# A change to a kernel

A Trainium2 kernel in raw Bass. Each change is traced through the code before it is run; then its result is given, and at the end why.

## The kernel

This version passes the check below. Parts that the changes do not touch are left out, as marked.

~~~python
import numpy as np
import concourse.bass as bass
from concourse import mybir
from contextlib import ExitStack
F32 = mybir.dt.float32
F16 = mybir.dt.float16
F8 = mybir.dt.float8e4
I32 = mybir.dt.int32
U8 = mybir.dt.uint8
ALU = mybir.AluOpType
ACT = mybir.ActivationFunctionType
AX = mybir.AxisListType
P = 128
D = 64
NB = 8
N_NODES = 12500
N_EDGES = 200000
# ... lines 18 to 21 left out
GT = TILES // GROUPS
GC = GT * P
BANKS = 4
BC = GC // BANKS
LO = 2048.0
UC = 64
# ... lines 28 to 33 left out
XT = 7
BD = 5
UB = -(-UC // BD)
BLOCKS = UNITS * UB
BQ = -(-BLOCKS // P)
FAR = 1 << 14
W = 64
ET = 8
HT = ET // 2
EG = ET * P
EH = EG // 2
STEPS = 98
EGROUPS = 2 * STEPS
ETILES = EGROUPS * ET
EP = ETILES * P
# ... lines 49 to 52 left out
ROWS = -(-N_EDGES // P) + 1
# ... lines 54 to 56 left out
    def __init__(self, eng, sem, start=0):
        self.eng, self.sem, self.start, self.n = eng, sem, start, 0
# ... lines 59 to 69 left out
    ch(nc.vector.tensor_reduce(out=s1, in_=x, op=ALU.add, axis=AX.X))
    ch(nc.vector.tensor_scalar(mean, s1, -1.0 / D, None, ALU.mult))
    ch(nc.vector.tensor_tensor(xc, x, mean.unsqueeze(2).to_broadcast(wide), ALU.add))
    ch(nc.vector.scalar_tensor_tensor(out=sq, in0=xc, scalar=1.0 / D, in1=xc, op0=ALU.mult, op1=ALU.mult))
# ... lines 74 to 78 left out
def split(nc, ch, v, table, tmp):
    ch(nc.vector.tensor_copy(table[:, :, 0:D], v))
    ch(nc.vector.tensor_tensor(tmp, v, table[:, :, 0:D], ALU.subtract))
    return nc.vector.tensor_scalar(table[:, :, D:2 * D], tmp, LO, None, ALU.mult)
def build(nc, w, out):
    x = w["x"]
    A = nc.dram_tensor("counts", (A_BYTES,), U8, kind="Internal").ap()
# ... lines 86 to 95 stand in the diff
        T = {}
        T["x"] = sb("x_sb", [P, TILES, D], F32)
        T["ident"] = sb("ident", [P, P], F32)
        T["M"] = sb("M_sb", [P, 4, D], F32)
        T["iib1"] = sb("iib1", [P, D], F32)
        T["eps"] = sb("eps", [P, 1], F32)
        T["deg"] = sb("deg", [P, TILES], F32)
        T["iota_w"] = sb("iota_w", [P, P], F32)
        T["group_base"] = sb("group_base", [P, GROUPS], F32)
        with ExitStack() as edge:
            esb = lambda n, s, d: edge.enter_context(nc.sbuf_tensor(n, s, d))
# ... lines 107 to 109 left out
            T["lane"] = esb("lane", [P, BQ * P + UB], F16)
            T["iota_n"] = esb("iota_n", [P, TILES * BD], F16)
# ... lines 112 to 127 stand in the diff
        sem = lambda n: c.enter_context(nc.semaphore(n))
        x_sb, ident = T["x"], T["ident"]
# ... lines 130 to 134 left out
        dT = sb("dT", [P, ETILES], I32)
# ... lines 136 to 141 left out
        iota_i = sb("iota_i", [P, P + 1 + BQ], I32)
        parity = sb("parity", [P, 1], I32)
        iota_c = sb("iota_c", [P, TILES * BD], I32)
        iota_p = sb("iota_p", [P, 1], F32)
# ... lines 146 to 150 left out
        near, far = sb("near", [P, BQ, P], F32), sb("far", [P, BQ, P], F32)
# ... lines 152 to 155 left out
        uv = sb("uv", [P, GT, 2, 2, 2, D], F16)
# ... lines 157 to 161 left out
        pib2 = sb("pib2", [D + 1, D], F32)
        Cab = sb("Cab", [D + 1, 2 * D], F32)
# ... lines 164 to 173 stand in the diff
        rows = pairs.rearrange("(r n) -> r n", n=2 * P)
        records = pairs.rearrange("(r n) -> r n", n=2)
        blk = c.enter_context(nc.Block())
        @blk.sync
        def _(sp):
            sp.dma_start(dT[:, :], w["dstT"]).then_inc(S["dT"], 16)
            sp.dma_start(targets, w["dst_seq"][EG:2 * EG + EP + EG].rearrange("(p h e) -> p h e", h=4, e=EH)).then_inc(S["targets"], 16)
            for r, t in ((w["src_row"], sA), (w["dst_row"], dA)):
# ... lines 182 to 187 stand in the diff
            sp.wait_ge(S["zrow"], 1)
            sp.dma_start(Ud[NP:NP + W, :], T["id_lo"][0:W, :].bitcast(F16).unsqueeze(1).to_broadcast([W, 2, P])).then_inc(S["st"], 16)
            sp.wait_ge(S["local"], 1)
            sp.dma_start(dst_local.rearrange("(p h e) -> p h e", h=4, e=EH), local).then_inc(S["kept"], 16)
            with sp.Fori(0, GROUPS) as g:
                sp.wait_ge(S["low"], 4 * g + 4)
# ... lines 194 to 199 stand in the diff
            sp.dma_start(irregular, fault_row[:, :]).then_inc(S["st"], 16)
            sp.wait_ge(S["st"], 16 * (2 * GROUPS + 2))
        @blk.gpsimd
        def _(pool):
# ... lines 204 to 209 stand in the diff
            pool.wait_ge(S["id0"], 1)
            pool.affine_select(out=ident[:, :], in_=ident[:, :], compare_op=ALU.not_equal, fill=1.0,
                               base=0, pattern=[[-1, P]], channel_multiplier=1).then_inc(S["ident"], 1)
# ... lines 213 to 219 left out
        def _(act):
            loads = [(ppW1[:, :], w["pp_W1"]), (ppW2[:, :], w["pp_W2"]), (piW2[:, :], w["pi_W2"]), (iiW1[:, :], w["ii_W1"]),
                     (piW1T[:, 0, 0:D], w["pi_W1T"][:, 0:D]), (piW1T[:, 1, 0:D], w["pi_W1T"][:, D:2 * D]), (piW1T[:, 1, D:D + 1], w["pi_b1"]),
                     (W3T[:, :, :], w["pi_W3T"]), (ppb1[:, :], w["pp_b1"]), (ppb2[:, :], w["pp_b2"]),
                     (pib2[D:D + 1, :], w["pi_b2"].rearrange("d a -> a d")), (T["iib1"][:, :], w["ii_b1"].to_broadcast([P, D]))]
# ... lines 225 to 230 stand in the diff
            cols = [512, 512, 512, GC - 3 * 512]
            act.wait_ge(S["eps"], 1)
            with act.Fori(0, GROUPS) as g:
                act.wait_ge(S["var"], g + 1)
                nc.scalar.activation(small[:, 2, :], small[:, 2, :], ACT.Sqrt, bias=T["eps"][:, :]).then_inc(S["root"], 1)
# ... lines 236 to 252 left out
            for i in range(2 * BQ // 4):
                act.wait_ge(S["turned"], i + 1)
                to = T["cell"] if i < BQ // 4 else T["lane"]
# ... lines 256 to 258 left out
        def _(dve):
# ... lines 260 to 270 left out
            nc.vector.memset(T["bias_ones"][:, :], 0.0)
            nc.vector.memset(T["plan"][:, ETILES:ETILES + ET], 0)
# ... lines 273 to 279 stand in the diff
            ch(nc.vector.tensor_scalar(parity[:, :], iota_i[:, P:P + 1], 1, None, ALU.bitwise_and))
# ... lines 281 to 292 stand in the diff
            dve.wait_ge(S["local"], 1)
            nc.vector.tensor_copy(base_row[:, :], dT[0:1, :]).then_inc(S["base"], 1)
            dve.wait_ge(S["basebc"], 1)
# ... lines 296 to 302 left out
            base = samples[:, :].rearrange("p (g t) -> p g t", t=HT)[:, :, 0]
# ... lines 304 to 316 left out
            for s in range(1, REACH + 1):
                ch(nc.vector.tensor_tensor(t1[:, 0:near_by], t2[:, 0:near_by], t2[:, s:s + near_by], ALU.bitwise_xor))
                ch(nc.vector.scalar_tensor_tensor(out=pairs_seen[:, 0:near_by], in0=t1[:, 0:near_by], scalar=0.0, in1=pairs_seen[:, 0:near_by], op0=ALU.is_equal, op1=ALU.add))
# ... lines 320 to 325 stand in the diff
            ch(nc.vector.tensor_tensor(near[:, :, :], ends[:, :, :, 1], start_of, ALU.is_lt))
            ch(nc.vector.tensor_reduce(out=found[:, :], in_=near[:, :, :], op=ALU.add, axis=AX.X))
            nc.vector.scalar_tensor_tensor(out=at[:, :], in0=row_of[:, :], scalar=float(P), in1=found[:, :], op0=ALU.mult, op1=ALU.add).then_inc(S["rec_at"], 1)
            dve.wait_ge(S["wtsdone"], 1)
            nc.vector.tensor_tensor(Cab[D:D + 1, D:2 * D], Cab[D:D + 1, D:2 * D], pib2[D:D + 1, :], ALU.add).then_inc(S["cab"], 1)
# ... lines 331 to 336 left out
            ch(nc.vector.tensor_copy(T["bias_rows"][0:1, 0, :], T["iib1"][0:1, :]))
            ch(nc.vector.tensor_tensor(T["iib1"][0:1, :], T["iib1"][0:1, :], T["bias_rows"][0:1, 0, :], ALU.subtract))
            ch(nc.vector.tensor_scalar(T["bias_rows"][32:33, 0, :], T["iib1"][0:1, :], LO, None, ALU.mult))
            for i in range(0, 33, 32):
                ch(nc.vector.tensor_copy(T["bias_rows"][i:i + 1, 1:ET, :], T["bias_rows"][i:i + 1, 0, :].unsqueeze(1).to_broadcast([1, ET - 1, D])))
# ... lines 342 to 348 left out
                    nc.vector.tensor_tensor(rest[:, ks, :, :], v, uv[:, ks, :, 0, 0, :], ALU.subtract).then_inc(S["tb_lo"], 1)
# ... lines 350 to 352 left out
                    nc.vector.tensor_scalar(uv[:, ks, 1, 1, :, :], rest[:, ks, 1, :].unsqueeze(2).to_broadcast(twice), LO, None, ALU.mult).then_inc(S["low"], 1)
# ... lines 354 to 378 left out
        def _(pe):
            mm = nc.tensor.matmul
# ... lines 381 to 398 left out
                pe.sem_inc(S["passed"], 1)
# ... lines 400 to 406 left out
                    pe.sem_inc(S["passed"], 1)
# ... lines 408 to 410 left out
                    pe.sem_inc(S["passed"], 1)
# ... lines 412 to 415 left out
                        pe.sem_inc(S["passed"], 1)
# ... lines 417 to 429 left out
                last.then_inc(S["turned"], 1)
            pe.wait_ge(S["faults"], 1)
# ... lines 432 to 445 stand in the diff
        from_node = two(sb, "from_node", [P, EG], F16)
        to_node = two(sb, "to_node", [P, ET, W], F32)
        gathered = two(sb, "gathered", [P, ET, 2, 2 * D], F16)
        msg = two(sb, "msg", [P, ET, D + 1], F32)
        lane_hot = two(sb, "lane_hot", [P, UB, P], F16)
# ... lines 451 to 462 stand in the diff
        target = sb("target", [P, ET], I32)
# ... lines 464 to 471 stand in the diff
            with eng.If(flag < 1):
                regular(eng)
# ... lines 474 to 482 stand in the diff
        taken_out = lambda g, i: 2 + UB * g + (i + 1)
        @blk.sync
        def _(sp):
# ... lines 486 to 492 stand in the diff
                        sp.dma_start(window[q][:, h, :], Ud.rearrange("n (s d) -> (n s) d", s=2)[bass.ds(bases[h] * 2, 2 * W), :]).then_inc(S[f"placed{q}"], 16)
                    load_basis(sp, g, basis[q], S[f"loaded{q}"])
# ... lines 495 to 497 left out
                    sp.sem_inc(S["passed"], 1)
# ... lines 499 to 506 left out
                    keep(t, 1)
                load(2 * STEPS + 1, STEPS, 1)
# ... lines 509 to 520 stand in the diff
                    sp.sem_inc(S["passed"], 1)
                    at = messages[bass.ds(g * EG, EG), :].rearrange("(t p) d -> p t d", p=P)
                    sp.dma_start(at, msg[0][:, :, :]).then_inc(V["stored"], 16)
                sp.wait_ge(V["stored"], 16 * EGROUPS)
# ... lines 525 to 528 left out
                        sp.sem_inc(S["passed"], 1)
# ... lines 530 to 534 left out
        def _(pool):
# ... lines 536 to 545 left out
            def general(pool):
                with pool.Fori(0, EGROUPS) as g:
                    pool.wait_ge(V["u"], 2 * g)
                    pool.sem_inc(S["passed"], 1)
# ... lines 550 to 552 left out
                    pool.sem_inc(S["passed"], 1)
                    for end, nodes in enumerate((Us, Ud)):
                        for i in range(ET):
                            pool.indirect_dma_start(gathered[end][:, i, :, :].rearrange("p s d -> p (s d)"), None, nodes, bass.IndirectOffsetOnAxis(ap=ends[:, end, i:i + 1], axis=0)).then_inc(V["rows"], 16)
                pool.wait_ge(V["rows"], 32 * ET * EGROUPS)
            choose(pool, regular, general)
# ... lines 559 to 565 stand in the diff
                        if i == 0:
                            act.wait_ge(S[f"kept{q}"], 16 * t)
                        n = min(BD, UC - BD * i)
                        act.wait_ge(S["counted"], multiplied(g, i))
# ... lines 570 to 587 stand in the diff
            def regular(dve):
# ... lines 589 to 599 stand in the diff
                    nc.vector.tensor_scalar(from_node[q][:, :], dst_all[q][:, :], T["row_node"][:, :], T["row_scale"][:, :], ALU.is_equal, ALU.mult).then_inc(S[f"from{q}"], 1)
                def place_to(t, q):
# ... lines 602 to 624 stand in the diff
                        dve.wait_ge(S["summed"], g + 1)
                        dve.wait_ge(S["added"], 2 * g + h)
                        there = aggT[:, bass.ds(bases[h], W)]
                        nc.vector.tensor_tensor(there, there, ps_w[0:D + 1, h, :], ALU.add).then_inc(S["added"], 1)
                place_from(0, 0)
# ... lines 630 to 660 stand in the diff
                with dve.Fori(0, GROUPS) as group:
                    with dve.Fori(0, EGROUPS) as g:
                        n = group * EGROUPS + g
                        dve.wait_ge(V["back"], 32 * n + 32)
# ... lines 665 to 670 left out
                            nc.vector.tensor_scalar(hot[i % 2], places[:, :], place[:, i:i + 1], None, ALU.is_equal).then_inc(V["hot"], 1)
                    for b in range(BANKS):
                        dve.wait_ge(V["used"], ET * EGROUPS * (group + 1))
                        nc.vector.tensor_copy(aggT[:, bass.ds(group * GC + b * BC, BC)], banks[b][0:D + 1, 0:BC]).then_inc(V["taken"], 1)
            choose(dve, regular, general)
        @blk.tensor
        def _(pe):
            mm = nc.tensor.matmul
            def regular(pe):
                pe.wait_ge(S["init"], 1)
                pe.sem_inc(S["m_done"], 4)
                pe.sem_inc(S["counted"], UB)
                def count(g, q, blocks):
                    for i in blocks:
                        if i == 0:
                            pe.wait_ge(S["lanes"], g + 1)
                        pe.wait_ge(S["cells"], written(g, i))
                        pe.wait_ge(S["emptied"], taken_out(g, i) - 2)
                        pe.sem_inc(S["passed"], 1)
                        mm(ps_c[(UB * q + i) % 2][:, 0:TILES * BD], lane_hot[q][:, i, :], cell_hot[i][:, :], start=True, stop=True).then_inc(S["counted"], 1)
                def sum_half(q, n, before, h):
# ... lines 692 to 695 left out
                        pe.sem_inc(S["passed"], 1)
                    for i in range(HT * h, HT * h + HT):
                        last = mm(ps_w[0:D + 1, h, :], msg[q][:, i, :], to_node[q][:, i, :], start=(i % HT == 0), stop=(i % HT == HT - 1))
                    if h:
                        last.then_inc(S["summed"], 1)
                def join(t, q, h):
# ... lines 702 to 739 stand in the diff
            def general(pe):
                pe.wait_ge(V["dve"], 1)
# ... lines 742 to 762 stand in the diff
                    pe.wait_ge(V["back"], 32 * n + 32)
                    for i in range(ET):
                        pe.wait_ge(V["hot"], ET * n + i + 1)
                        pe.sem_inc(S["passed"], 1)
# ... lines 767 to 776 left out
def after_edges(nc, T, x, w):
    with ExitStack() as c:
        sb = lambda n, s, d: c.enter_context(nc.sbuf_tensor(n, s, d))
        sem = lambda n: c.enter_context(nc.semaphore(n))
# ... lines 781 to 784 left out
        S = {n: sem("f_" + n) for n in "w0 w x0 x used read passed".split()}
# ... lines 786 to 822 left out
def dense(nc, T, A_units, w, out, G):
    with ExitStack() as c:
        sb = lambda n, s, d: c.enter_context(nc.sbuf_tensor(n, s, d))
        sem = lambda n: c.enter_context(nc.semaphore(n))
        x_sb, ident, deg = T["x"], T["ident"], T["deg"]
# ... lines 828 to 844 left out
        S = {n: sem("d_" + n) for n in "w w0 wready deg1 deg2 dve var root input a_free staged tp tp_out sums agg_out post read hidden hidden_out passed".split()}
        a_in = [sem(f"d_a_in{i}") for i in range(SLOTS)]
        ends = sb("ends_d", [P, 2, XT], I32)
        place = sb("place_d", [P, XT], F32)
        places = sb("places_d", [P, GC], F16)
        rows = sb("rows_d", [P, XT, D], F32)
        ring_bytes = ring[:, :, :, :, :].rearrange("p s u k c -> p (s u k c)")
        hot = [ring_bytes[:, 2 * GC * i:2 * GC * (i + 1)].bitcast(F16) for i in range(XT)]
        V = {n: sem("g_" + n) for n in "table ends rows known gathered placed hot used".split()}
# ... lines 854 to 885 left out
                            sp.sem_inc(S["passed"], 1)
# ... lines 887 to 891 left out
                    sp.sem_inc(S["passed"], 1)
# ... lines 893 to 904 left out
                    pool.sem_inc(S["passed"], 1)
# ... lines 906 to 913 left out
                pool.sem_inc(S["passed"], 1)
                pool.dma_reset()
                pool.sem_clear(V["rows"])
                pool.sem_clear(V["ends"])
# ... lines 918 to 926 left out
                    pool.sem_inc(S["passed"], 1)
        @blk.scalar
        def _(act):
# ... lines 930 to 932 left out
            def root(n):
# ... lines 934 to 962 left out
        def _(dve):
# ... lines 964 to 969 left out
            nc.vector.tensor_scalar(IHL[D:P, :], ident[D:P, D:P], 1.0 / LO, None, ALU.mult).then_inc(S["w0"], 1)
# ... lines 971 to 986 left out
                dve.sem_inc(S["passed"], 1)
                ch(centre_and_scale(nc, ch, x_sb[:, at, :], xc[:, :, :], sq[:, :, :], small, to, S["var"], S["root"], n))
            for k in range(GT):
                nc.vector.tensor_scalar(places[:, k * P:(k + 1) * P], T["iota_w"][:, :], float(k * P), None, ALU.add).then_inc(V["placed"], 1)
# ... lines 991 to 999 left out
                        nc.vector.tensor_scalar(hot[i], places[:, :], place[:, i:i + 1], None, ALU.is_equal).then_inc(V["hot"], 1)
# ... lines 1001 to 1006 left out
                        dve.sem_inc(S["passed"], 1)
# ... lines 1008 to 1019 left out
            for n, kind in enumerate(KINDS):
                to = table[(n + 1) % 2]
# ... lines 1022 to 1066 left out
        def _(pe):
            mm = nc.tensor.matmul
# ... lines 1069 to 1074 left out
                pe.sem_inc(S["passed"], 1)
# ... lines 1076 to 1085 left out
                    pe.sem_inc(S["passed"], 1)
# ... lines 1087 to 1098 left out
                pe.sem_inc(S["passed"], 1)
# ... lines 1100 to 1109 left out
                pe.sem_inc(S["passed"], 1)
# ... lines 1111 to 1120 left out
                    pe.sem_inc(S["passed"], 1)
# ... lines 1122 to 1164 left out
                    pe.sem_inc(S["passed"], 1)
# ... lines 1166 to 1168 left out
    after = (P - 1) * SPAN + KW - N_EDGES
# ... lines 1170 to 1172 left out
def edge_pairs(src, dst):
    pad = ROWS * P - N_EDGES
    pairs = np.stack([np.concatenate([src, np.zeros(pad, np.int32)]), np.concatenate([dst, np.full(pad, FAR, np.int32)])], axis=1)
    return np.ascontiguousarray(pairs.reshape(-1)).astype(np.int32)
def lay_out(x, src, dst, edge_attr_8, **w):
    flat = np.ascontiguousarray
    pad = EP - N_EDGES
    src_row, dst_row = padded_edges(src, dst)
    tiles = lambda a, v: flat(np.concatenate([a, np.full(pad, v, np.int32)]).reshape(ETILES, P).T)
    return {
# ... lines 1183 to 1189 stand in the diff
        "pi_b1": w["L0_gnn_pi_b1"].reshape(D, 1), "pi_W2": w["L0_gnn_pi_W2"], "pi_b2": w["L0_gnn_pi_b2"].reshape(D, 1),
        "pi_W3T": flat(w["L0_gnn_pi_W3"].reshape(D, D, NB).transpose(1, 2, 0)),
# ... lines 1192 to 1207 left out
~~~

## The check

Each version is built for the chip and then run in the instruction-level simulator with its race detector on. The run must end, and the outputs must be finite and agree with the reference within bounds. A version can fail by a data race, a semaphore race, a deadlock, NaN or inf, wrong values, a read of memory that it has not written, or a refusal by the build. The simulator fills memory that was never written with NaN and refuses most reads of bytes that still belong to an earlier tile.

## Change 1, to the kernel above

~~~diff
--- before.py
+++ after.py
@@ -86,10 +86,11 @@
     Us = nc.dram_tensor("u_source", (NP, 4 * D), F16, kind="Internal").ap()
     Ud = nc.dram_tensor("u_target", (NP + W, 4 * D), F16, kind="Internal").ap()
     dst_local = nc.dram_tensor("dst_local", (EP + 2 * EG,), F16, kind="Internal").ap()
+    basis16 = nc.dram_tensor("basis_halves", (2 * NB, EP + 2 * EG), F16, kind="Internal").ap()
     messages = nc.dram_tensor("messages", (EP, D + 1), F32, kind="Internal").ap()
     rows16 = nc.dram_tensor("feature_rows", (NP, D), F32, kind="Internal").ap()
     irregular = nc.dram_tensor("irregular", (1, 1), I32, kind="Internal").ap()
-    G = {"messages": messages, "rows": rows16, "irregular": irregular, "src": w["srcT"], "dst": w["dstT"], "dst_local": dst_local}
+    G = {"messages": messages, "rows": rows16, "irregular": irregular, "src": w["srcT"], "dst": w["dstT"], "dst_local": dst_local, "basis16": basis16}
     A_units = A.rearrange("(u p k c) -> u p k c", u=UNITS, p=P, k=TILES)
     with ExitStack() as ctx:
         sb = lambda n, s, d: ctx.enter_context(nc.sbuf_tensor(n, s, d))
@@ -112,16 +113,17 @@
             T["id_hi"] = esb("id_hi", [P, P], F16)
             T["id_lo"] = esb("id_lo", [P, P], F16)
             T["bases"] = esb("bases", [1, 2 * EGROUPS + 6], I32)
+            T["pick"] = esb("pick", [2 * NB, 4, P], F16)
             T["row_node"] = esb("row_node", [P, 1], F32)
             T["row_scale"] = esb("row_scale", [P, 1], F32)
             T["bias_rows"] = esb("bias_rows", [33, ET, D], F16)
             T["bias_ones"] = esb("bias_ones", [33, P], F16)
-            prepare(nc, T, x, w, Us, Ud, dst_local, irregular)
+            prepare(nc, T, x, w, Us, Ud, dst_local, basis16, irregular)
             T["aggT"] = esb("aggT", [D + 1, NP + W], F32)
             edges(nc, T, A_units, Us, Ud, w, G)
             after_edges(nc, T, x, w)
         dense(nc, T, A_units, w, out, G)
-def prepare(nc, T, x, w, Us, Ud, dst_local, irregular):
+def prepare(nc, T, x, w, Us, Ud, dst_local, basis16, irregular):
     with ExitStack() as c:
         sb = lambda n, s, d: c.enter_context(nc.sbuf_tensor(n, s, d))
         ps = lambda n, s: c.enter_context(nc.psum_tensor(n, s, F32))
@@ -164,10 +166,19 @@
         DP = (EP + 2 * EG) // (4 * EH)
         targets = rec[0:DP, :, :].rearrange("p q n -> p (q n)")[:, 0:4 * EH].rearrange("p (h e) -> p h e", h=4)
         local = far[0:DP, :, :].rearrange("p q n -> p (q n)")[:, 0:2 * EH].bitcast(F16).rearrange("p (h e) -> p h e", h=4)
+        BP = 8
+        BW = NB * (EP + 2 * EG) // P // BP
+        early = uv[:, :, :, :, :, :].rearrange("p k s h t d -> p (k s h t d)").bitcast(F32)
+        bas = [early[:, i * BW:(i + 1) * BW] for i in range(2)]
+        bas16 = [sb("bas16", [P, 2, BW], F16)[:, :, :], near[:, :, :].rearrange("p q e -> p (q e)").bitcast(F16)[:, 0:2 * BW].rearrange("p (h n) -> p h n", h=2)]
+        pick_i = sb("pick_i", [2 * NB, 4, 2, D], I32)
+        pick_b, pick_s = sb("pick_b", [2 * NB, 1], F32), sb("pick_s", [2 * NB, 1], F32)
+        basis_rows = w["basisT"].rearrange("b (s n) -> (b s) n", s=P // NB)
+        half_rows = basis16.rearrange("(h b) (s n) -> h (b s) n", h=2, s=P // NB)
         psA = ps("psA", [P, 4, 512])
         psB = ps("psB", [P, 4, 512])
         S = {n: sem("p_" + n) for n in (
-            "x keys srcT dT targets local kept zrow w w0 iotas id0 ident dve wts wtsdone cab base basebc h_ready tp tp_ev z1 z1_ev z2 z2_ev tb tb_ev tb_lo low st xinit var root eps "
+            "x keys srcT dT bas0 bas1 bas_hi bas_rest bas_lo bas_out0 bas_out1 targets local kept zrow w w0 iotas id0 ident dve wts wtsdone cab base basebc h_ready tp tp_ev z1 z1_ev z2 z2_ev tb tb_ev tb_lo low st xinit var root eps "
             "chunk_at chunk rec_at rec cell lane turned turned_ev faults faultsum fault_out passed".split())}
         n_weights = 12
         pairs = w["pairs"]
@@ -182,6 +193,16 @@
                 lap = bass.AP(tensor=r.tensor, offset=r.offset, ap=[[SPAN, P], [1, KW]])
                 sp.dma_start(t[:, :], lap).then_inc(S["keys"], 16)
             sp.dma_start(x_sb[:, 0:TILES - 1, :], x[0:(TILES - 1) * P, :].rearrange("(k p) d -> p k d", p=P)).then_inc(S["x"], 16)
+            def basis_in(i):
+                sp.dma_start(bas[i % 2], basis_rows[:, i * BW:(i + 1) * BW]).then_inc(S[f"bas{i % 2}"], 16)
+            for i in range(2):
+                basis_in(i)
+            for i in range(BP):
+                sp.wait_ge(S["bas_lo"], i + 1)
+                for h in range(2):
+                    sp.dma_start(half_rows[h, :, i * BW:(i + 1) * BW], bas16[i % 2][:, h, :]).then_inc(S[f"bas_out{i % 2}"], 16)
+                if i + 2 < BP:
+                    basis_in(i + 2)
             sp.wait_ge(S["xinit"], 1)
             sp.dma_start(x_sb[0:TAIL, TILES - 1, :], x[(TILES - 1) * P:N_NODES, :]).then_inc(S["x"], 16)
             sp.dma_start(T["plan"][:, 0:ETILES], w["srcT"]).then_inc(S["srcT"], 16)
@@ -194,6 +215,8 @@
                 sp.dma_start(Us.rearrange("(k p) d -> p k d", p=P)[:, bass.ds(g * GT, GT), :], uv[:, :, 0, :, :, :].rearrange("p k s h d -> p k (s h d)")).then_inc(S["st"], 16)
                 sp.dma_start(Ud[0:NP, :].rearrange("(k p) d -> p k d", p=P)[:, bass.ds(g * GT, GT), :], uv[:, :, 1, :, :, :].rearrange("p k s h d -> p k (s h d)")).then_inc(S["st"], 16)
             sp.wait_ge(S["kept"], 16)
+            for i in range(2):
+                sp.wait_ge(S[f"bas_out{i}"], 16 * BP)
             sp.wait_ge(S["st"], 16 * (2 * GROUPS + 1))
             sp.wait_ge(S["srcT"], 16)
             sp.wait_ge(S["fault_out"], 1)
@@ -204,6 +227,7 @@
             nc.gpsimd.iota(iota_i[:, 0:P], pattern=[[1, P]], base=0, channel_multiplier=0).then_inc(S["iotas"], 1)
             nc.gpsimd.iota(iota_i[:, P:P + 1], pattern=[[0, 1]], base=0, channel_multiplier=1).then_inc(S["iotas"], 1)
             nc.gpsimd.iota(iota_i[:, P + 1:P + 1 + BQ], pattern=[[P, BQ]], base=0, channel_multiplier=1).then_inc(S["iotas"], 1)
+            nc.gpsimd.iota(pick_i[:, :, :, :], pattern=[[2, 4], [1, 2], [0, D]], base=0, channel_multiplier=0).then_inc(S["iotas"], 1)
             nc.gpsimd.iota(iota_c[:, :], pattern=[[1, TILES * BD]], base=0, channel_multiplier=0).then_inc(S["iotas"], 1)
             nc.gpsimd.memset(x_sb[:, TILES - 1, :], 0.0).then_inc(S["xinit"], 1)
             nc.gpsimd.memset(ident[:, :], 0.0).then_inc(S["id0"], 1)
@@ -225,6 +249,13 @@
             assert len(loads) == n_weights
             for t, a in loads:
                 act.dma_start(t, a).then_inc(S["w"], 16)
+            for i in range(BP):
+                act.wait_ge(S[f"bas{i % 2}"], 16 * (i // 2 + 1))
+                if i >= 2:
+                    act.wait_ge(S[f"bas_out{i % 2}"], 32 * (i // 2))
+                nc.scalar.copy(bas16[i % 2][:, 0, :], bas[i % 2]).then_inc(S["bas_hi"], 1)
+                act.wait_ge(S["bas_rest"], i + 1)
+                nc.scalar.activation(bas16[i % 2][:, 1, :], bas[i % 2], ACT.Copy, scale=LO).then_inc(S["bas_lo"], 1)
             act.wait_ge(S["wts"], 1)
             nc.scalar.copy(Cab[:, :], psA[0:D + 1, 0, 0:2 * D])
             nc.scalar.copy(T["M"][:, :, :], psA[:, 2, 0:4 * D].rearrange("p (c m) -> p c m", c=4)).then_inc(S["wtsdone"], 1)
@@ -273,7 +304,7 @@
             nc.vector.memset(T["lane"][:, BQ * P:BQ * P + UB], -1.0)
             nc.vector.memset(T["cell"][:, BQ * P:BQ * P + UB], -1.0)
             nc.vector.memset(faults[:, 6:7], 1.0)
-            dve.wait_ge(S["iotas"], 4)
+            dve.wait_ge(S["iotas"], 5)
             nc.vector.tensor_copy(T["iota_w"][:, :], iota_i[:, 0:P])
             nc.vector.tensor_copy(T["iota_n"][:, :], iota_c[:, :])
             nc.vector.tensor_copy(iota_p[:, :], iota_i[:, P:P + 1])
@@ -281,12 +312,20 @@
             ch(nc.vector.tensor_scalar(T["row_scale"][:, :], parity[:, :], 1.0 / LO - 1.0, 1.0, ALU.mult, ALU.add))
             ch(nc.vector.tensor_scalar(parity[:, :], iota_i[:, P:P + 1], 1, None, ALU.logical_shift_right))
             ch(nc.vector.tensor_copy(T["row_node"][:, :], parity[:, :]))
+            ch(nc.vector.tensor_scalar(parity[0:2 * NB, :], iota_i[0:2 * NB, P:P + 1], NB - 1, None, ALU.bitwise_and))
+            ch(nc.vector.tensor_copy(pick_b[:, :], parity[0:2 * NB, :]))
+            ch(nc.vector.tensor_scalar(pick_s[:, :], iota_p[0:2 * NB, :], NB - 0.5, 1.0 / LO - 1.0, ALU.is_gt, ALU.mult))
+            ch(nc.vector.tensor_scalar(pick_s[:, :], pick_s[:, :], 1.0, None, ALU.add))
+            nc.vector.tensor_scalar(T["pick"][:, :, :].rearrange("r k p -> r (k p)"), pick_i[:, :, :, :].rearrange("r k h d -> r (k h d)"), pick_b[:, :], pick_s[:, :], ALU.is_equal, ALU.mult)
             nc.vector.memset(T["bias_ones"][0:1, :], 1.0)
             nc.vector.memset(T["bias_ones"][32:33, :], 1.0 / LO)
             ch(nc.vector.tensor_copy(block_f[:, :], iota_i[:, P + 1:P + 1 + BQ]))
             ch(nc.vector.tensor_scalar(unit_i[:, :], block_f[:, :], 5042.0, None, ALU.mult))
             ch(nc.vector.tensor_scalar(unit_i[:, :], unit_i[:, :], 16, None, ALU.logical_shift_right))
             ch(nc.vector.scalar_tensor_tensor(out=first[:, :], in0=block_f[:, :], scalar=float(BD), in1=unit_i[:, :], op0=ALU.mult, op1=ALU.subtract))
+            for i in range(BP):
+                dve.wait_ge(S["bas_hi"], i + 1)
+                nc.vector.tensor_tensor(bas[i % 2], bas[i % 2], bas16[i % 2][:, 0, :], ALU.subtract).then_inc(S["bas_rest"], 1)
             dve.wait_ge(S["targets"], 16)
             nc.vector.tensor_tensor(local, targets, targets[:, :, 0].unsqueeze(2).to_broadcast([DP, 4, EH]), ALU.subtract).then_inc(S["local"], 1)
             dve.wait_ge(S["dT"], 16)
@@ -320,6 +359,7 @@
             ch(nc.vector.tensor_reduce(out=faults[:, 2:3], in_=pairs_seen[:, 0:near_by], op=ALU.add, axis=AX.X))
             ch(nc.vector.tensor_scalar(faults[:, 2:3], faults[:, 2:3], 8.5, None, ALU.is_gt))
             dve.wait_ge(S["chunk"], 16 * BQ)
+            dve.wait_ge(S["bas_out1"], 16 * BP)
             lines = [P, BQ, P]
             ends = rec[:, :, :].rearrange("p q (e h) -> p q e h", h=2)
             start_of = first[:, :].unsqueeze(2).to_broadcast(lines)
@@ -432,14 +472,15 @@
             pe.wait_ge(S["turned_ev"], 2 * BQ // 4)
             mm(psB[0:1, 3, 0:1], faults[:, 5:6], faults[:, 6:7], start=True, stop=True).then_inc(S["faultsum"], 1)
 def edges(nc, T, A_units, Us, Ud, w, G):
-    dst_seq, basisT = w["dst_seq"], w["basisT"]
+    dst_seq, basis16 = w["dst_seq"], G["basis16"]
     with ExitStack() as c:
         sb = lambda n, s, d: c.enter_context(nc.sbuf_tensor(n, s, d))
         ps = lambda n, s: c.enter_context(nc.psum_tensor(n, s, F32))
         sem = lambda n: c.enter_context(nc.semaphore(n))
         two = lambda f, n, *a: [f(f"{n}{q}", *a) for q in range(2)]
         spare = T["x"][:, :, :].rearrange("p k d -> p (k d)")
-        basis = [sb("basis", [P, 4, EG], F32), spare[:, 0:4 * EG].rearrange("p (b e) -> p b e", b=4)]
+        basis = two(sb, "basis", [2 * NB, EG], F16)
+        u = [sb(f"u{i}", [P, 512], F32) for i in range(4)]
         z = [sb(f"z{i}", [P, 4, 512], F32) for i in range(3)] + [spare[:, 4 * EG:4 * EG + 2048].rearrange("p (b e) -> p b e", b=4)]
         dst_all = two(sb, "dst_all", [P, EG], F16)
         window = two(sb, "window", [P, 2, 2 * D], F16)
@@ -451,12 +492,12 @@
         cell_hot = [sb(f"cell_hot{i}", [P, TILES * BD], F16) for i in range(UB)]
         unit = two(sb, "unit", [P, TILES, UC], F8)
         ps_u = two(ps, "ps_u", [P, 512])
-        ps_m = two(ps, "ps_m", [P, ET, D])
+        ps_b = two(ps, "ps_b", [P, 512])
+        ps_m = ps("ps_m", [P, ET, D])
         ps_w = ps("ps_w", [P, 2, W])
-        ps_iota = ps("ps_iota", [P, P])
         ps_c = two(ps, "ps_c", [P, 512])
         aggT = T["aggT"]
-        S = {n: sem("e_" + n) for n in ("init iota from0 from1 to0 to1 loaded0 loaded1 placed0 placed1 rows0 rows1 u0 u1 z_done m_done tanh0 tanh1 summed added "
+        S = {n: sem("e_" + n) for n in ("init from0 from1 to0 to1 loaded0 loaded1 placed0 placed1 rows0 rows1 u0 u1 u_out z_done m_done copied tanh0 tanh1 summed added "
                                         "lanes cells counted emptied kept0 kept1 passed").split()}
         messages = G["messages"]
         ends = sb("ends", [P, 2, ET], I32)
@@ -464,8 +505,8 @@
         place = sb("place", [P, ET], F32)
         places = spare[:, 0:GC]
         hot = [t[:, :, :].rearrange("p b e -> p (b e)")[:, 0:GC] for t in z[0:2]]
-        banks = [t[:, :] for t in ps_u] + [t[:, :, :].rearrange("p t d -> p (t d)") for t in ps_m]
-        V = {n: sem("v_" + n) for n in "dve basis ends rows u z m tanh stored back placed hot used taken".split()}
+        banks = [t[:, :] for t in (*ps_u, *ps_b)]
+        V = {n: sem("v_" + n) for n in "dve basis ends rows u u_out copied z m tanh stored back placed hot used taken".split()}
         blk = c.enter_context(nc.Block())
         def choose(eng, regular, general):
             flag = eng.value_load(G["irregular"], min_val=0, max_val=1)
@@ -474,9 +515,7 @@
             with eng.Else():
                 general(eng)
         def load_basis(eng, g, to, signal):
-            for h in range(2):
-                rows = basisT[bass.ds(2 * g + h, 1), :].to_broadcast([D, 4 * EG])
-                eng.dma_start(to[h * D:(h + 1) * D, :, :].rearrange("p b e -> p (b e)"), rows).then_inc(signal, 16)
+            eng.dma_start(to[:, :], basis16[:, bass.ds(g * EG, EG)]).then_inc(signal, 16)
         base_of = lambda eng, g, h: eng.value_load(T["bases"][0:1, bass.ds(2 * g + 2 + h, 1)], min_val=0, max_val=N_NODES)
         written = lambda g, i: UB * g + (i + 1)
         multiplied = lambda g, i: UB + UB * g + (i + 1)
@@ -486,7 +525,7 @@
             def regular(sp):
                 def load(g, t, q):
                     bases = [base_of(sp, g, h) for h in range(2)]
-                    sp.wait_ge(S["z_done"], 4 * t + 2 * q)
+                    sp.wait_ge(S["z_done"], 16 * t + 8 * q + 8)
                     sp.sem_inc(S["passed"], 1)
                     sp.dma_start(dst_all[q][:, :], G["dst_local"][bass.ds(g * EG, EG)].unsqueeze(0).to_broadcast([P, EG])).then_inc(S[f"placed{q}"], 16)
                     for h in range(2):
@@ -509,12 +548,12 @@
                 for q in range(2):
                     keep(STEPS - 1, q)
                 for q in range(2):
-                    sp.wait_ge(S[f"loaded{q}"], 32 * (STEPS + 1))
+                    sp.wait_ge(S[f"loaded{q}"], 16 * (STEPS + 1))
                     sp.wait_ge(S[f"placed{q}"], 48 * (STEPS + 1))
                     sp.wait_ge(S[f"kept{q}"], 16 * STEPS)
             def general(sp):
                 with sp.Fori(0, EGROUPS) as g:
-                    sp.wait_ge(V["z"], 2 * g)
+                    sp.wait_ge(V["z"], 8 * g)
                     sp.sem_inc(S["passed"], 1)
                     load_basis(sp, g, basis[0], V["basis"])
                     sp.wait_ge(V["tanh"], g + 1)
@@ -559,7 +598,13 @@
         @blk.scalar
         def _(act):
             def regular(act):
+                act.wait_ge(S["init"], 1)
                 act.sem_inc(S["emptied"], 2)
+                act.sem_inc(S["u_out"], 2)
+                def take_u(t, q, h):
+                    act.wait_ge(S[f"u{q}"], 2 * t + h + 1)
+                    act.wait_ge(S["z_done"], 16 * t + 8 * q + 4 * h + 4)
+                    nc.scalar.copy(u[2 * q + h][:, :], ps_u[h][:, :]).then_inc(S["u_out"], 1)
                 def empty(t, q, blocks):
                     g = 2 * t + q
                     for i in blocks:
@@ -570,18 +615,28 @@
                         act.sem_inc(S["passed"], 1)
                         got = ps_c[(UB * q + i) % 2][:, 0:TILES * BD].rearrange("p (k j) -> p k j", j=BD)
                         nc.scalar.copy(unit[q][:, :, BD * i:BD * i + n], got[:, :, 0:n], saturate=False).then_inc(S["emptied"], 1)
+                for h in range(2):
+                    take_u(0, 0, h)
                 with act.Fori(0, STEPS) as t:
                     for q in range(2):
-                        empty(t, q, range(0, UB - 1))
+                        following = (t, 1) if q == 0 else (t + 1, 0)
+                        for h in range(2):
+                            take_u(*following, h)
+                            empty(t, q, [h])
+                        empty(t, q, range(2, UB - 1))
                         act.wait_ge(S["m_done"], 4 + 4 * t + 2 * q + 2)
-                        nc.scalar.activation(msg[q][:, :, 0:D], ps_m[q][:, :, :], ACT.Tanh).then_inc(S[f"tanh{q}"], 1)
+                        nc.scalar.activation(msg[q][:, :, 0:D], ps_m[:, :, :], ACT.Tanh).then_inc(S[f"tanh{q}"], 1)
                         empty(t, q, [UB - 1])
             def general(act):
                 with act.Fori(0, EGROUPS) as g:
+                    for h in range(2):
+                        act.wait_ge(V["u"], 2 * g + h + 1)
+                        act.wait_ge(V["z"], 8 * g)
+                        nc.scalar.copy(u[h][:, :], ps_u[h][:, :]).then_inc(V["u_out"], 1)
                     act.wait_ge(V["m"], 2 * g + 2)
                     act.wait_ge(V["stored"], 16 * g)
                     act.sem_inc(S["passed"], 1)
-                    nc.scalar.activation(msg[0][:, :, 0:D], ps_m[0][:, :, :], ACT.Tanh).then_inc(V["tanh"], 1)
+                    nc.scalar.activation(msg[0][:, :, 0:D], ps_m[:, :, :], ACT.Tanh).then_inc(V["tanh"], 1)
             choose(act, regular, general)
         @blk.vector
         def _(dve):
@@ -589,11 +644,9 @@
                 nc.vector.memset(aggT[:, :], 0.0)
                 for q in range(2):
                     nc.vector.memset(msg[q][:, :, :], 1.0)
-                nc.vector.tensor_copy(ps_iota[:, :], T["iota_w"][:, :]).then_inc(S["iota"], 1)
                 nc.vector.memset(to_node[1][:, :, :], 0.0)
                 dve.sem_inc(S["init"], 1)
-                dve.sem_inc(S["z_done"], 2)
-                dve.wait_ge(S["iota"], 1)
+                dve.sem_inc(S["z_done"], 16)
                 def place_from(t, q):
                     dve.wait_ge(S[f"placed{q}"], 48 * t + 48)
                     dve.wait_ge(S[f"u{q}"], 2 * t)
@@ -602,23 +655,24 @@
                     g = 2 * t + q
                     dve.wait_ge(S["summed"], g)
                     places = T["dloc"][:, bass.ds(g * ET, ET)].unsqueeze(2).to_broadcast([P, ET, W])
-                    nc.vector.tensor_tensor(to_node[q][:, :, :], ps_iota[:, 0:W].unsqueeze(1).to_broadcast([P, ET, W]), places, ALU.is_equal).then_inc(S[f"to{q}"], 1)
+                    nc.vector.tensor_tensor(to_node[q][:, :, :], T["iota_w"][:, 0:W].unsqueeze(1).to_broadcast([P, ET, W]), places, ALU.is_equal).then_inc(S[f"to{q}"], 1)
                 def place_lanes(t, q):
                     g = 2 * t + q
                     dve.wait_ge(S["counted"], UB * g)
                     lanes = T["lane"][:, bass.ds(g * UB, UB)].unsqueeze(2).to_broadcast([P, UB, P])
-                    nc.vector.tensor_tensor(lane_hot[q][:, :, :], ps_iota[:, :].unsqueeze(1).to_broadcast([P, UB, P]), lanes, ALU.is_equal).then_inc(S["lanes"], 1)
+                    nc.vector.tensor_tensor(lane_hot[q][:, :, :], T["iota_n"][:, 0:P].unsqueeze(1).to_broadcast([P, UB, P]), lanes, ALU.is_equal).then_inc(S["lanes"], 1)
                 def place_cells(t, q, blocks):
                     g = 2 * t + q
                     for i in blocks:
                         dve.wait_ge(S["counted"], multiplied(g - 1, i))
                         nc.vector.tensor_scalar(cell_hot[i][:, :], T["iota_n"][:, :], T["cell"][:, bass.ds(g * UB + i, 1)], None, ALU.is_equal).then_inc(S["cells"], 1)
-                def multiply(t, q, h):
-                    n = 4 * t + 2 * q + h
-                    dve.wait_ge(S[f"loaded{q}"], 32 * t + 32)
-                    dve.wait_ge(S[f"u{q}"], 2 * t + h + 1)
-                    dve.wait_ge(S["m_done"], n + 1)
-                    nc.vector.tensor_tensor(z[2 * q + h][:, :, :], ps_u[h][:, :].unsqueeze(1).to_broadcast([P, 4, 512]), basis[q][:, :, 512 * h:512 * h + 512], ALU.mult).then_inc(S["z_done"], 1)
+                def multiply(t, q, n):
+                    g, h, k = 2 * t + q, n // 4, n % 4
+                    if k == 0:
+                        dve.wait_ge(S["u_out"], 2 * g + h + 3)
+                        dve.wait_ge(S["m_done"], 2 * g + h + 1)
+                    dve.wait_ge(S["copied"], 8 * g + n + 1)
+                    nc.vector.tensor_tensor(z[2 * q + h][:, k, :], ps_b[n % 2][:, :], u[2 * q + h][:, :], ALU.mult).then_inc(S["z_done"], 1)
                 def add(g):
                     bases = [base_of(dve, g - 1, h) for h in range(2)]
                     for h in range(2):
@@ -630,31 +684,43 @@
                 place_from(0, 1)
                 place_lanes(0, 0)
                 place_cells(0, 0, range(UB))
-                for h in range(2):
-                    multiply(0, 0, h)
+                for n in range(8):
+                    multiply(0, 0, n)
                 with dve.Fori(0, STEPS) as t:
                     for q in range(2):
                         g = 2 * t + q
                         following = (t, 1) if q == 0 else (t + 1, 0)
                         place_to(t, q)
+                        multiply(*following, 0)
                         place_from(t + 1, q)
-                        multiply(*following, 0)
-                        place_cells(*following, range(0, 2))
                         multiply(*following, 1)
+                        place_cells(*following, [0, 1])
+                        multiply(*following, 2)
+                        place_cells(*following, [2])
+                        multiply(*following, 3)
                         place_lanes(*following)
+                        multiply(*following, 4)
+                        place_cells(*following, [3])
+                        multiply(*following, 5)
+                        place_cells(*following, [4])
+                        multiply(*following, 6)
+                        place_cells(*following, [5])
+                        multiply(*following, 7)
                         add(g)
-                        place_cells(*following, range(2, UB))
+                        place_cells(*following, range(6, UB))
                 add(EGROUPS)
             def general(dve):
                 ch = Chain(dve, V["dve"])
                 nc.vector.memset(aggT[:, :], 0.0)
                 ch(nc.vector.memset(msg[0][:, :, :], 1.0))
                 with dve.Fori(0, EGROUPS) as g:
-                    for h in range(2):
-                        dve.wait_ge(V["basis"], 32 * g + 32)
-                        dve.wait_ge(V["u"], 2 * g + h + 1)
-                        dve.wait_ge(V["m"], 2 * g)
-                        nc.vector.tensor_tensor(z[h][:, :, :], ps_u[h][:, :].unsqueeze(1).to_broadcast([P, 4, 512]), basis[0][:, :, 512 * h:512 * h + 512], ALU.mult).then_inc(V["z"], 1)
+                    for n in range(8):
+                        h, k = n // 4, n % 4
+                        if k == 0:
+                            dve.wait_ge(V["u_out"], 2 * g + h + 1)
+                            dve.wait_ge(V["m"], 2 * g)
+                        dve.wait_ge(V["copied"], 8 * g + n + 1)
+                        nc.vector.tensor_tensor(z[h][:, k, :], ps_b[n % 2][:, :], u[h][:, :], ALU.mult).then_inc(V["z"], 1)
                 for k in range(GT):
                     last = nc.vector.tensor_scalar(places[:, k * P:(k + 1) * P], T["iota_w"][:, :], float(k * P), None, ALU.add)
                 ch(last)
@@ -702,38 +768,50 @@
                     if h == 0:
                         pe.wait_ge(S[f"from{q}"], t + 1)
                         pe.wait_ge(S[f"rows{q}"], 16 * ET * (t + 1))
-                    pe.wait_ge(S["z_done"], 4 * t + 2 * q + h + 1)
+                    pe.wait_ge(S["u_out"], 4 * t + 2 * q + h + 1)
                     pe.sem_inc(S["passed"], 1)
                     mm(ps_u[h][:, :], window[q][:, h, :], from_node[q][:, 512 * h:512 * h + 512], start=True, stop=False)
                     for i in range(HT):
                         mm(ps_u[h][:, i * P:(i + 1) * P], gathered[q][:, HT * h + i, 0, :], T["id_hi"][:, :], start=False, stop=False)
                         last = mm(ps_u[h][:, i * P:(i + 1) * P], gathered[q][:, HT * h + i, 1, :], T["id_lo"][:, :], start=False, stop=(i == HT - 1))
                     last.then_inc(S[f"u{q}"], 1)
+                def copy_basis(t, q, n):
+                    if n == 0:
+                        pe.wait_ge(S[f"loaded{q}"], 16 * t + 16)
+                    pe.wait_ge(S["z_done"], 8 * (2 * t + q) + n + 15)
+                    pe.sem_inc(S["passed"], 1)
+                    mm(ps_b[n % 2][:, :], T["pick"][:, n % 4, :], basis[q][:, 512 * (n // 4):512 * (n // 4) + 512], start=True, stop=True).then_inc(S["copied"], 1)
                 for h in range(2):
                     join(0, 0, h)
+                for n in range(8):
+                    copy_basis(0, 0, n)
                 with pe.Fori(0, STEPS) as t:
                     for q in range(2):
                         g = 2 * t + q
                         following = (t, 1) if q == 0 else (t + 1, 0)
-                        join(*following, 0)
-                        count(g, q, [0])
-                        join(*following, 1)
-                        count(g, q, [1])
+                        for h in range(2):
+                            join(*following, h)
+                            copy_basis(*following, h)
+                            count(g, q, [h])
                         for h in range(2):
                             sum_half(1 - q, t + q, g, h)
+                            copy_basis(*following, 2 + h)
                             count(g, q, [2 + h])
-                        pe.wait_ge(S[f"tanh{q}"], t)
+                        pe.wait_ge(S[f"tanh{1 - q}"], t + q)
                         pe.sem_inc(S["passed"], 1)
-                        mm(ps_m[q][:, :, :].rearrange("p t d -> p (t d)"), T["bias_ones"][:, :], T["bias_rows"][:, :, :].rearrange("p t d -> p (t d)"), start=True, stop=False)
-                        for h in range(2):
-                            pe.wait_ge(S["z_done"], 4 * t + 2 * q + h + 3)
-                            pe.sem_inc(S["passed"], 1)
-                            for i in range(HT):
-                                for k in range(4):
-                                    last = mm(ps_m[q][:, HT * h + i, :], z[2 * q + h][:, k, i * P:(i + 1) * P], T["M"][:, k, :], start=False, stop=(h == 1 and i == HT - 1 and k == 3))
-                                if i == HT - 1:
-                                    last.then_inc(S["m_done"], 1)
-                                count(g, q, [4 + HT * h + i])
+                        mm(ps_m[:, :, :].rearrange("p t d -> p (t d)"), T["bias_ones"][:, :], T["bias_rows"][:, :, :].rearrange("p t d -> p (t d)"), start=True, stop=False)
+                        for i in range(ET):
+                            h = i // HT
+                            if i % HT == 0:
+                                pe.wait_ge(S["z_done"], 16 * t + 8 * q + 4 * h + 20)
+                                pe.sem_inc(S["passed"], 1)
+                            for k in range(4):
+                                last = mm(ps_m[:, i, :], z[2 * q + h][:, k, i % HT * P:(i % HT + 1) * P], T["M"][:, k, :], start=False, stop=(i == ET - 1 and k == 3))
+                            if i % HT == HT - 1:
+                                last.then_inc(S["m_done"], 1)
+                            count(g, q, [4 + i])
+                            if i < 4:
+                                copy_basis(*following, 4 + i)
                         count(g, q, [UB - 1])
                 for h in range(2):
                     sum_half(1, STEPS, EGROUPS, h)
@@ -742,21 +820,27 @@
                 with pe.Fori(0, EGROUPS) as g:
                     pe.wait_ge(V["rows"], 32 * ET * (g + 1))
                     for h in range(2):
-                        pe.wait_ge(V["z"], 2 * g)
+                        pe.wait_ge(V["z"], 8 * g)
                         pe.sem_inc(S["passed"], 1)
                         for i in range(4):
                             for n in range(4):
                                 last = mm(ps_u[h][:, i * P:(i + 1) * P], gathered[n // 2][:, 4 * h + i, n % 2, :], T["id_lo" if n % 2 else "id_hi"][:, :], start=(n == 0), stop=(n == 3))
                         last.then_inc(V["u"], 1)
+                    pe.wait_ge(V["basis"], 16 * g + 16)
+                    for n in range(8):
+                        if n >= 2:
+                            pe.wait_ge(V["z"], 8 * g + n - 1)
+                        pe.sem_inc(S["passed"], 1)
+                        mm(ps_b[n % 2][:, :], T["pick"][:, n % 4, :], basis[0][:, 512 * (n // 4):512 * (n // 4) + 512], start=True, stop=True).then_inc(V["copied"], 1)
                     pe.wait_ge(V["tanh"], g)
                     pe.sem_inc(S["passed"], 1)
-                    mm(ps_m[0][:, :, :].rearrange("p t d -> p (t d)"), T["bias_ones"][:, :], T["bias_rows"][:, :, :].rearrange("p t d -> p (t d)"), start=True, stop=False)
+                    mm(ps_m[:, :, :].rearrange("p t d -> p (t d)"), T["bias_ones"][:, :], T["bias_rows"][:, :, :].rearrange("p t d -> p (t d)"), start=True, stop=False)
                     for h in range(2):
-                        pe.wait_ge(V["z"], 2 * g + h + 1)
+                        pe.wait_ge(V["z"], 8 * g + 4 * h + 4)
                         pe.sem_inc(S["passed"], 1)
                         for i in range(4):
                             for k in range(4):
-                                last = mm(ps_m[0][:, 4 * h + i, :], z[h][:, k, i * P:(i + 1) * P], T["M"][:, k, :], start=False, stop=(h == 1 and i == HT - 1 and k == 3))
+                                last = mm(ps_m[:, HT * h + i, :], z[h][:, k, i * P:(i + 1) * P], T["M"][:, k, :], start=False, stop=(h == 1 and i == HT - 1 and k == 3))
                         last.then_inc(V["m"], 1)
                 pe.wait_ge(V["tanh"], EGROUPS)
                 def add_up(n, first=False, final=False):
@@ -1183,7 +1267,7 @@
         "x": x, "src_row": src_row, "dst_row": dst_row, "pairs": edge_pairs(src, dst),
         "srcT": tiles(src, 0), "dstT": tiles(dst, N_NODES),
         "dst_seq": np.concatenate([np.zeros(EG, np.int32), dst, np.full(pad + 2 * EG, N_NODES, np.int32)]),
-        "basisT": flat(np.concatenate([edge_attr_8, np.zeros((pad + 2 * EG, NB), np.float32)]).reshape(EGROUPS + 2, EG, 4, 2).transpose(0, 3, 2, 1)).reshape(2 * EGROUPS + 4, 4 * EG),
+        "basisT": flat(np.concatenate([edge_attr_8, np.zeros((pad + 2 * EG, NB), np.float32)]).T),
         "pp_W1": w["L0_gnn_pp_W1"], "pp_b1": w["L0_gnn_pp_b1"].reshape(D, 1),
         "pp_W2": w["L0_gnn_pp_W2"], "pp_b2": w["L0_gnn_pp_b2"].reshape(D, 1),
         "pi_W1T": flat(w["L0_gnn_pi_W1"].reshape(2, D, D).transpose(2, 0, 1)).reshape(D, 2 * D),
~~~

### Trace

1. The hunks, in order.
- `build`: new DRAM `basis16` [16, EP+2·EG] F16, new `T["pick"]` [16,4,128] F16.
- `prepare`: `bas[0..1]` alias `uv`; `bas16[1]` aliases `near`; new `pick_i`, `pick_b`, `pick_s`, seven `bas*` semaphores.
- SP: basis loads and stores, final waits on `bas_out`. Pool: a fifth iota. ACT: hi copy and lo scale. DVE: `iotas` 5, `pick`, the subtract, a wait on `bas_out1`.
- `edges`: `basis` becomes [16,1024] F16; new `u[0..3]`, `ps_b[0..1]`; one `ps_m`; `ps_iota` gone; `load_basis` is one DMA.
- SP thresholds rescaled; ACT `take_u`; DVE `multiply` in 8 parts; PE `copy_basis`; general branches rescaled.
- Host: `basisT` is [8, EP+2·EG].

2. Sizes. EP = 1568·128 = 200704; EP+2·EG = 202752. BW = 8·202752/128/8 = 1584. `basis_rows` is [128, 12672] = 8·1584 columns. The host array has N_EDGES+pad+2·EG = 202752 columns. With GC = 3200 (taken from `GC - 3 * 512` fitting a bank is impossible above 2048), GC ≤ 2048, so GT ≤ 16; TILES = 98 suggests GT = 14. `uv` then holds 14·512 F16 = 3584 F32 ≥ 2·1584 = 3168. `near` needs 2·BW = 3168 F16; it has BQ·256. `local` already takes 1024 F16 of `far`; UB = 13 and about 196 units give BLOCKS ≈ 2548, BQ = 20, 5120 F16. UNITS is not printed. PSUM in `edges`: 2+2+1+1+2 = 8 banks, where the old set was 2+2+1+1+2.

3. The basis ring. Load i+2 follows `sp.wait_ge(S["bas_lo"], i + 1)`, which follows ACT's last read and, through `bas_rest`, DVE's subtract. One load per `bas{q}` is in flight. ACT at i=2 waits `bas_out0` ≥ 32: the two stores of i=0, with the next ones issued only after `bas_lo` 3. At i=7: `bas_out1` ≥ 96. Totals: 4 trips·32 = 128 = 16·BP. DVE's subtract reads `bas` after `bas_hi`, chained to the load. `near` is next written after `dve.wait_ge(S["bas_out1"], 16 * BP)`.

4. Does `uv` get written while `bas` is live? The last readers are ACT's activation at i=7 and DVE's subtract. The `uv` writers on ACT and DVE are left out. DVE's printed `uv` write at `S["low"]` stands after the `bas_out1` wait, which follows `bas_lo` 8. An ACT write of `uv` after its own read lies behind the waits `var`/`root`; DVE increments `var` in lines not printed. Left open.

5. Deadlock in `prepare`? SP now blocks on `bas_lo` before the tail `x` load and `srcT`. DVE's subtract loop stands before `wait_ge(S["targets"])`; its earlier waits printed are `iotas` only. ACT's loop comes before `wts`. No cycle appears in the printed lines.

6. `pick`. `pick_i[r,k,h,d]` = 2k+h; `pick_b` = r&7; `pick_s` = 1 for r<8, 1/LO for r>7.5. Output partition h·64+d of matmul k gets basis 2k+h, hi plus lo/2048. The old layout had `transpose(0,3,2,1)` with b = 2k+h, h on the partition half: the same. `iota_p` is written by an unchained `tensor_copy` and first read seven chained instructions later; the chain's waits follow later instructions of the same in-order queue, and `pick_s` reads after those waits. `parity[0:16]` is rewritten after the chained copy to `row_node`. Both pointer scalars are F32. 1/2048 is exact in F16.

7. `z_done` starts at 16; multiply n of group g brings it to 16+8g+n+1.
- `copy_basis(g,n)` waits 8g+n+15 = multiply n−2 done, the last reader of `ps_b[n%2]`. For g=0, n=0: 15, n=1: 16; n=2: 17.
- `multiply` waits `copied` ≥ 8g+n+1: its own copy.
- Message matmuls wait 8g+4h+20 = 16+8g+4h+4: the four parts of half h.
- SP `load(g)` waits 8g+8 = all multiplies of group g−2 (16+8(g−2)+8), hence its copies from `basis[q]` and joins reading `window[q]`. The first loads wait 8 and 16, met by the initial 16.
- `take_u(g,h)` waits 8g+4h+4 = half h of group g−2 read from `u[2q+h]`.

8. `u_out` starts at 2; take (g,h) makes it 2g+h+3, which `multiply` waits for. `join(g,h)` waits 2g+h+1 = take (g−1,h), the last reader of `ps_u[h]`. `m_done` starts at 4; `multiply` waits 2g+h+1, as before: 4+2(g−2)+h+1. `ps_m`: the bias matmul of g waits `tanh{1-q}` ≥ t+q: g=0 waits 0; g=1 waits `tanh0` 1; g=2 waits `tanh1` 1. Each is the tanh of g−1.

9. Are the bulk increments ordered against waits? `dve.sem_inc(S["z_done"], 16)` crosses SP's threshold 8 and PE's 15 in one step, and SP's first wait has no `init` wait. The old increment of 2 landed exactly on the only thresholds 0, 1 (join h=0, after `init`) and 2. SP's wait of 8 is met only by this one increment, so no other increment can meet it. `act.sem_inc(S["u_out"], 2)` against PE's wait ≥1: likewise a single candidate. A checker objecting to a threshold inside a jump is possible but not shown.

10. Cycle in the steady loop, trip g, f = g+1. PE: join(f,0), copy(f,0), count 0, join(f,1), copy(f,1), count 1. ACT: take(f,0), empty 0, take(f,1), empty 1. DVE: place_to, mult(f,0) needs take(f,0), copy 0, `m_done` of g−1. place_from(t+1,q) needs `u{q}` of g, long done. cells(f,[0,1]) need counts 0,1 of g: issued before copy 2. PE sum_half, copy 2 (needs mult 0), count 2, copy 3 (mult 1), count 3. cells(f,2) needs count 2. place_lanes(f) needs `counted` ≥ UB·f = counts of g−1. Copy 4 after count 4 needs mult 2; copy 5 needs mult 3; copy 6 needs mult 4, which follows place_lanes; copy 7 needs mult 5, after cells(f,3), count 3 done. cells 4, 5 need counts 4, 5. add(g) needs `summed` g+1, done early. cells 6..12 need the remaining counts, which need only ACT's empties. ACT empties 2..11, then tanh after `m_done`, issued before count 11... count 11 precedes tanh and follows `m_done`; count 12 needs empty 10. Prologue: joins, takes, then copies alternate with multiplies. No cycle.

11. Removed `ps_iota` and its wait. `iota_n[:, 0:128]` holds 0..127 (490 entries, F16), written in `prepare`. Both SBUF inputs start at partition 0. `multiply` has one PSUM input. The last trip reads `basis16` group 196 and the final load group 197, ending at 202752: in range and written.

12. General branch: join waits `z` ≥ 8g, implying `u_out` of g−1; copies wait 8g+n−1; totals fit. SBUF in `edges` shrinks (16 KiB out, 13 KiB in); `prepare` grows about 9.4 KiB, total not formable.

13. No certain fault was found. Possible ones, in order: space in `prepare`, the `uv` alias, the jump increments. The riskiest new access is `ps_b` reuse, closed by `pe.wait_ge(S["z_done"], 8 * (2 * t + q) + n + 15)`. A pass is expected.

Verdict before the run: it passes the check (chance of passing: 66 in 100).

### Result

The version passed the check. It also gave the right result on a Trainium2 chip.

## Why change 1 passed

A near version failed with a data race:

~~~text
PsumBankConflict: PSUM bank conflict (core 0): PE WRITE(ps_wi) and the earlier DVE READ(ps_wi) both use PSUM bank 5, partitions 0-31, and nothing orders them: the earlier instruction is DVE instruction #277 and engine PE is only synchronized with DVE instructions through #276.
Prior Instruction I-6765 : DVE TensorTensor out=[dt.float32@to_node0_set:[[512, 128], [1, 512]]] in=[dt.float32@ps_wi_set+128:[[512, 128], [0, 8], [1, 64]], dt.float32@dloc_set:R[DVE_tmp_6770][[1568, 128], [1, 8], [0, 64]]] op=AluOpType.is_equal  update:S[e_to0]++1
[cut]
~~~

From that version to this one (the hunks that bear on the fault; one other is left out):

~~~diff
--- before.py
+++ after.py
@@ -495,10 +495,8 @@
         ps_b = two(ps, "ps_b", [P, 512])
         ps_m = ps("ps_m", [P, ET, D])
-        ps_wi = ps("ps_wi", [P, 512])
-        ps_w = ps_wi[:, 0:2 * W].rearrange("p (h n) -> p h n", h=2)
-        ps_iota = ps_wi[:, 2 * W:2 * W + P]
+        ps_w = ps("ps_w", [P, 2, W])
         ps_c = two(ps, "ps_c", [P, 512])
         aggT = T["aggT"]
-        S = {n: sem("e_" + n) for n in ("init iota from0 from1 to0 to1 loaded0 loaded1 placed0 placed1 rows0 rows1 u0 u1 u_out z_done m_done copied tanh0 tanh1 summed added "
+        S = {n: sem("e_" + n) for n in ("init from0 from1 to0 to1 loaded0 loaded1 placed0 placed1 rows0 rows1 u0 u1 u_out z_done m_done copied tanh0 tanh1 summed added "
                                         "lanes cells counted emptied kept0 kept1 passed").split()}
         messages = G["messages"]
@@ -660,10 +656,10 @@
                     dve.wait_ge(S["summed"], g)
                     places = T["dloc"][:, bass.ds(g * ET, ET)].unsqueeze(2).to_broadcast([P, ET, W])
-                    nc.vector.tensor_tensor(to_node[q][:, :, :], ps_iota[:, 0:W].unsqueeze(1).to_broadcast([P, ET, W]), places, ALU.is_equal).then_inc(S[f"to{q}"], 1)
+                    nc.vector.tensor_tensor(to_node[q][:, :, :], T["iota_w"][:, 0:W].unsqueeze(1).to_broadcast([P, ET, W]), places, ALU.is_equal).then_inc(S[f"to{q}"], 1)
                 def place_lanes(t, q):
                     g = 2 * t + q
                     dve.wait_ge(S["counted"], UB * g)
                     lanes = T["lane"][:, bass.ds(g * UB, UB)].unsqueeze(2).to_broadcast([P, UB, P])
-                    nc.vector.tensor_tensor(lane_hot[q][:, :, :], ps_iota.unsqueeze(1).to_broadcast([P, UB, P]), lanes, ALU.is_equal).then_inc(S["lanes"], 1)
+                    nc.vector.tensor_tensor(lane_hot[q][:, :, :], T["iota_n"][:, 0:P].unsqueeze(1).to_broadcast([P, UB, P]), lanes, ALU.is_equal).then_inc(S["lanes"], 1)
                 def place_cells(t, q, blocks):
                     g = 2 * t + q
~~~

The tightest spot is the PSUM budget in `edges`. The two `ps_b` banks, with one `ps_m` dropped, would make nine tensors if `ps_iota` stayed: 2+2+1+1+1+2. The change removes `ps_iota`, keeps `ps_w = ps("ps_w", [P, 2, W])` alone, and has `place_to` and `place_lanes` read `T["iota_w"][:, 0:W]` and `T["iota_n"][:, 0:P]` from SBUF. That leaves eight.

The near version packed `ps_w` and `ps_iota` into one `ps_wi`, bank 5 in the message. I-6765 is `place_to` reading `ps_wi_set+128` into `to_node0`. The message names the PE write only as `WRITE(ps_wi)` and cuts the instruction; the only printed matmul into that tensor is the `sum_half` one into `ps_w[0:D + 1, h, :]`. The columns are disjoint, yet the message finds PE synchronized only through DVE #276.

The deciding rule comes from the Trainium skill, "PSUM — Partial Sum Buffer": two engines on one bank and quadrant collide even at different addresses, so guards go by bank. The message agrees. In the starting kernel the same read was safe because `ps_iota` was a separate tensor, likely in its own bank. The near version on a chip: not run.

The new `ps_b` ring holds through `pe.wait_ge(S["z_done"], 8 * (2 * t + q) + n + 15)`, which waits for multiply n−2.

The trace in hindsight. Steps 2 and 11 decided it: eight banks, and the index reads moved to SBUF. Neither names bank sharing as the danger avoided; step 13 ranks `ps_b` reuse riskiest.

False: step 2, "With GC = 3200"; `GC - 3 * 512` in one bank bounds GC at 2048, as the step then says. Step 9, "landed exactly on the only thresholds 0, 1 … and 2"; the old increment of 2 jumped over threshold 1. Step 2, "`local` already takes 1024 F16 of `far`"; the slice `0:2 * EH` is 1024 F32 words, which is 2048 F16. Step 12, "about 9.4 KiB"; `bas16`, `pick_i`, `pick`, `pick_b` and `pick_s` add 6336+2048+1024+8 = 9416 bytes, about 9.2 KiB.

Guesses or left-out lines: GT, TILES, UNITS, BQ (steps 2, 11), the `uv` writers (step 4), DVE's earlier waits (step 5). The result settles space in `prepare`, the `uv` and `near` aliases, and the bulk increments.

To carry over. When a raw Bass change adds PSUM tensors to a phase that already uses eight banks, recount the banks and check that no bank holds both a matmul output and data that another engine reads unordered. Disjoint columns in one bank and quadrant give no protection.
